# Convolutional tokens, cross-attention to a context, and capacity-limited switch expert layer

A Trainium2 kernel in raw Bass, and a series of changes to it. Each change is traced through the code, then its result is given.

The kernel turns 64 sequences into convolution tokens, normalises them, attends to a 1024-entry context, routes every token to one of 16 experts and writes the result to `out`. Each engine runs its own program: a setup part, a software pipeline over 32 groups of two sequences in which the stages of several groups overlap, and an expert phase over pairs of experts with two `ex`, `etok` and `eout` buffers. The pipeline stores a pass-through value for every token in `out` and scatters the routed rows into `slots_dram`. The expert phase loads each expert's region, multiplies it on the tensor engine from high and low parts, finishes it on the vector engine and scatters it to `out` from GPSIMD. Ordering between engines is by explicit semaphores, whose thresholds in the pipeline and the expert phase are mostly computed from the group or expert index, and the eight PSUM banks are reused across these phases.

## The inputs

The reference program's inputs, by name, type and shape:

~~~text
x: float32 [64, 250, 64]
L0_tok_W0: float32 [128, 256]
L0_tok_b0: float32 [128]
L0_tok_W1: float32 [128, 512]
L0_tok_b1: float32 [128]
L0_tok_W2: float32 [128, 1024]
L0_tok_b2: float32 [128]
L0_tok_pos: float32 [1, 250, 128]
L0_attn_context_embed: float32 [1024, 128]
L0_attn_Wq: float32 [128, 128]
L0_attn_bq: float32 [128]
L0_attn_Wk: float32 [128, 128]
L0_attn_bk: float32 [128]
L0_attn_Wv: float32 [128, 128]
L0_attn_bv: float32 [128]
L0_attn_Wo: float32 [128, 128]
L0_attn_bo: float32 [128]
L0_ffn_switch_w: float32 [16, 128]
L0_ffn_switch_b: float32 [16]
L0_ffn_expert_w: float32 [16, 128, 128]
L0_ffn_expert_b: float32 [16, 128]
~~~

## The kernel

This version passes the check below. Parts that the changes do not touch are left out, as marked.

~~~python
from contextlib import ExitStack
import concourse.bass as bass
from concourse import mybir
BATCH, SEQ, CH = 64, 250, 64
D = 128
TAPS = (4, 8, 16)
LEN = SEQ - max(TAPS) + 1
SLOTS = LEN + 1
TILE = SLOTS // 2
NT = 4
GROUPS = BATCH // 2
COLS = NT * TILE
GTOK = 2 * LEN
PAIRS = max(TAPS) // 2
CTX = 1024
NC = CTX // 128
SCALE = float(D) ** -0.5
EPS = 1e-5
E = 16
NTOK = BATCH * LEN
CAP = int(1.2 * NTOK / E)
ET = -(-CAP // 128)
REGION = ET * 128
ROW = 272
XN0, H20, PR, TOK = 0, 128, 256, 257
FAR = 1.0e6
VW = 2 * D + 2
UNROLL = 4
LAST_LAG = 3
RING = 4
class Tau:
    def __init__(self, i, c):
        self.i, self.c = i, c
    def at(self, lag, k=1, off=0):
        const = k * (self.c - lag) + off
        return const if self.i is None else self.i * (UNROLL * k) + const
    def halves(self, lag, k, off=0):
        const = k * ((self.c - lag) // 2) + off
        return const if self.i is None else self.i * (UNROLL // 2 * k) + const
    def slot(self, lag, n):
        return (self.c - lag) % n
    def has(self, lag):
        return self.i is not None or 0 <= self.c - lag < GROUPS
    def peeled(self):
        return self.i is None
def wait(eng, sem, value):
    if isinstance(value, int) and value <= 0:
        return
    eng.wait_ge(sem, value)
def pipeline(eng, step):
    for c in range(LAST_LAG):
        step(Tau(None, c))
    with eng.Fori(0, (GROUPS - 1 - LAST_LAG) // UNROLL) as i:
        for c in range(LAST_LAG, LAST_LAG + UNROLL):
            step(Tau(i, c))
    for c in range(GROUPS - 1, GROUPS + LAST_LAG):
        step(Tau(None, c))
def expert_pairs(eng, body):
    body(0)
    with eng.Fori(1, E // 2) as i:
        body(i)
class Chain:
    def __init__(self, eng, sem, per_group):
        self.eng, self.sem, self.n, self.base, self.k = eng, sem, per_group, 0, 0
    def begin(self, tau, lag):
        self.base, self.k = tau.at(lag, self.n), 0
    def add(self, ins):
        ins.then_inc(self.sem, 1)
        self.k += 1
    def sync(self, back=0):
        self.eng.wait_ge(self.sem, self.base + (self.k - back))
    def end(self):
        assert self.k == self.n, (self.k, self.n)
def build(nc, x, w0, b0, w1, b1, w2, b2, pos, ctxe, wq, bq, wk, bk, wv, bv, wo, bo, sw, sbias, ew, eb, out):
    dt = mybir.dt
    f32, f32r, bf16, i32 = dt.float32, dt.float32r, dt.bfloat16, dt.int32
    ALU = mybir.AluOpType
    ACT = mybir.ActivationFunctionType
    X = mybir.AxisListType.X
    slots_dram = nc.dram_tensor("slots", (E * REGION, ROW), f32, kind="Internal").ap()
    out_rows = out.rearrange("b l d -> (b l) d")
    ctx = ExitStack()
    with ctx:
        def on(stack):
            return lambda name, shape, t=f32: stack.enter_context(nc.sbuf_tensor(name, shape, t))
        def sem(name):
            return ctx.enter_context(nc.semaphore(name))
# ... lines 88 to 174 left out
        bank = [ctx.enter_context(nc.psum_tensor(f"bank{k}", [128, 512], f32)) for k in range(8)]
        WA, WB, MAXB, SCB, PVB = bank[0], bank[1], bank[2:4], bank[4:6], bank[6:8]
# ... lines 177 to 184 left out
        score_ready, exp_ready, plo_ready = sem("score_ready"), sem("exp_ready"), sem("plo_ready")
        pv_ready, h2_ready = sem("pv_ready"), sem("h2_ready")
        var2_ready, rstd2_ready, shift2_ready, x2_ready = sem("var2_ready"), sem("rstd2_ready"), sem("shift2_ready"), sem("x2_ready")
        x2T_ready, x2hi_ready, x2lo_ready = sem("x2T_ready"), sem("x2hi_ready"), sem("x2lo_ready")
        logits_ready, logits_read, rel_ready, erel_ready = sem("logits_ready"), sem("logits_read"), sem("rel_ready"), sem("erel_ready")
        hot_ready, count_ready, count_read, row_ready = sem("hot_ready"), sem("count_ready"), sem("count_read"), sem("row_ready")
        out_ready = sem("out_ready")
        scattered = [sem(f"scattered{k}") for k in range(2)]
        stored = [sem(f"stored{k}") for k in range(2)]
        c_ln1, c_ln2, c_max, c_pv, c_rt1, c_rt2, c_out = (sem(n) for n in ("c_ln1", "c_ln2", "c_max", "c_pv", "c_rt1", "c_rt2", "c_out"))
        ld_ex = [sem(f"ld_ex{k}") for k in range(2)]
        exT_ready, exhi_ready, exlo_ready, ey_ready, ey_read, eout_ready, etok_ready = (sem(n) for n in ("exT_ready", "exhi_ready", "exlo_ready", "ey_ready", "ey_read", "eout_ready", "etok_ready"))
        ex_free = sem("ex_free")
        pool_passed = sem("pool_passed")
        final = [sem(f"final{k}") for k in range(2)]
        block = ctx.enter_context(nc.Block())
        marks = {}
        @block.vector
        def _(dve):
            v = nc.vector
            n_ev = [0]
            def seq(ins, mark=None):
                ins.then_inc(su_ev, 1)
                n_ev[0] += 1
                dve.wait_ge(su_ev, n_ev[0])
                if mark:
                    marks[mark] = n_ev[0]
            def split(hi, lo, src, mark=None):
                seq(v.tensor_copy(hi, src))
                seq(v.tensor_tensor(lo, src, hi.bitcast(f32), ALU.subtract), mark)
            seq(v.memset(posb[:, :, :], 0.0))
            seq(v.memset(x_hi[:, :, SEQ - 1].bitcast(f32), 0.0))
            seq(v.memset(x_lo[:, :, SEQ - 1].bitcast(f32), 0.0))
            seq(v.memset(xn[:, :, 0], 1.0))
            seq(v.memset(row[0][:, :, :], 0.0))
            seq(v.memset(row[1][:, :, :], 0.0))
            seq(v.memset(hot[:, NT, :], 0.0))
            dve.wait_ge(consts, 3)
            seq(v.tensor_copy(ident_b[:, :], ident[:, :]))
            dve.wait_ge(ld_conv, 48)
            n1, n0 = TAPS[1] * CH, TAPS[0] * CH
            seq(v.tensor_tensor(w_raw[:, 0:n1], w_raw[:, 0:n1], w_raw1[:, :], ALU.add))
            seq(v.tensor_tensor(w_raw[:, 0:n0], w_raw[:, 0:n0], w_raw0[:, :], ALU.add))
            seq(v.tensor_scalar(w_raw[:, :], w_raw[:, :], 1.0 / 3, None, ALU.mult), "taps")
            dve.wait_ge(su_pe, 1)
            for half in range(2):
                cols = slice(half * 512, (half + 1) * 512)
                split(conv_hi[:, cols], conv_lo[:, cols], bank[half][:, :], "conv")
            dve.wait_ge(ld_pos, 80)
            seq(v.tensor_tensor(b_raw[:, 0, :], b_raw[:, 0, :], b_raw[:, 1, :], ALU.add))
# ... lines 235 to 265 left out
            for half in range(2):
                js = slice(half * 4, half * 4 + 4)
                seq(v.tensor_tensor(val_f[:, js, :], bank[4 + half][:, :].rearrange("p (j c) -> p j c", c=D), bo4, ALU.add), "val_f")
            split(val3[:, :, 0:D], val3[:, :, D + 2:VW], val_f[:, :, :])
            seq(v.memset(val3[:, :, D].bitcast(f32), 1.0))
            seq(v.memset(val3[:, :, D + 1].bitcast(f32), 0.0))
            for q in range(4):
                dve.wait_ge(su_pe, 9 + q)
                cols = slice(q * 512, (q + 1) * 512)
                split(ew_hi[:, cols], ew_lo[:, cols], bank[(6 + q) % 8][:, :], f"ew{q}")
            dve.wait_ge(consts, 10)
            dve.wait_ge(ld_moe, 80)
            seq(v.tensor_scalar(base[:, :], code[:, 0, :], -float(REGION), float(E * REGION - 1), ALU.mult, ALU.add), "setup")
            ln1, ln2 = Chain(dve, c_ln1, 6), Chain(dve, c_ln2, 6)
            mx, pv = Chain(dve, c_max, 2), Chain(dve, c_pv, 2 * NT)
            rt1, rt2 = Chain(dve, c_rt1, 7), Chain(dve, c_rt2, 8)
            def x_low(tau, lag):
                dve.wait_ge(xhi_ready, tau.at(lag, 1, 1))
                cols = (slice(None), slice(None), slice(0, SEQ - 1))
                v.tensor_tensor(x_lo[cols], WA[:, 0:2 * SEQ].rearrange("p (b s) -> p b s", b=2)[cols],
                                x_hi[cols].bitcast(f32), ALU.subtract).then_inc(xlo_ready, 1)
            def stats(src, st, tmp, chain, ready, tau, lag):
                for t in range(NT):
                    ins = v.bn_stats(st[:, t, :], src[:, t, :])
                chain.add(ins)
                chain.sync()
                chain.add(v.tensor_tensor(tmp[:, 0, :], st[:, :, 1], st[:, :, 4], ALU.add))
                chain.add(v.tensor_tensor(tmp[:, 1, :], st[:, :, 1], st[:, :, 4], ALU.subtract))
                chain.add(v.tensor_tensor(tmp[:, 2, :], st[:, :, 2], st[:, :, 5], ALU.add))
                chain.sync(1)
                chain.add(v.tensor_tensor(tmp[:, 3, :], tmp[:, 1, :], tmp[:, 1, :], ALU.mult))
                chain.sync()
                chain.add(v.scalar_tensor_tensor(tmp[:, 4, :], tmp[:, 2, :], 4.0 / D, tmp[:, 3, :], ALU.mult, ALU.add))
                chain.sync()
                v.tensor_scalar(tmp[:, 5, :], tmp[:, 4, :], 0.25, EPS, ALU.mult, ALU.add).then_inc(ready, 1)
                chain.end()
            def shift(tmp, rstd_ready, done, tau, lag):
                dve.wait_ge(rstd_ready, tau.at(lag, 1, 1))
                v.scalar_tensor_tensor(tmp[:, 7, :], tmp[:, 0, :], -0.5, tmp[:, 6, :], ALU.mult, ALU.mult).then_inc(done, 1)
            def maxima(tau, ks):
                for k in ks:
                    dve.wait_ge(half_ready, tau.at(1, 2 * NT, k + 1))
                    v.reduce_max(half_max[:, k // 2, k % 2:k % 2 + 1], MAXB[k % 2][0:TILE, :], X).then_inc(half_read, 1)
            def max_rows(tau):
                mx.begin(tau, 1)
                dve.wait_ge(half_read, tau.at(1, 2 * NT, 2 * NT))
                mx.add(v.tensor_tensor(row_max[:, :], half_max[:, :, 0], half_max[:, :, 1], ALU.max))
                mx.sync()
                mx.add(v.tensor_copy(max_hi[:, :], row_max[:, :]))
                mx.sync()
                v.tensor_tensor(max_lo[:, :], row_max[:, :], max_hi[:, :], ALU.subtract).then_inc(max_ready, 1)
                mx.end()
            def combine(tau, t):
                k, b = tau.slot(2, 2), PVB[t % 2]
                if t == 0:
                    pv.begin(tau, 2)
                    wait(dve, scattered[k], tau.halves(2, 64))
                dve.wait_ge(pv_ready, tau.at(2, NT, t + 1))
                pv.add(v.reciprocal(rden[:, t:t + 1], b[0:TILE, D:D + 1]))
# ... lines 325 to 381 left out
            def pass_through(tau):
                k = tau.slot(3, 2)
                wait(dve, stored[k], tau.halves(3, 32))
                dve.wait_ge(x2_ready, tau.at(3, 1, 1))
                for t in range(NT):
                    ins = v.scalar_tensor_tensor(out_b[k][:, t, :], row[k][:, t, XN0:XN0 + D], row[k][:, t, PR:PR + 1],
                                                 row[k][:, t, H20:H20 + D], ALU.mult, ALU.add)
                ins.then_inc(out_ready, 1)
            def step(tau):
                if tau.has(1):
                    maxima(tau, (0, 1))
                if tau.has(3):
                    dve.wait_ge(x2hi_ready, tau.at(3, 1, 1))
                    v.tensor_tensor(x2T_lo[:, :], WA[:, 0:COLS], x2T_hi[:, :].bitcast(f32), ALU.subtract).then_inc(x2lo_ready, 1)
                if tau.has(1):
                    maxima(tau, (2, 3, 4))
                if tau.has(3):
                    logits(tau)
                if tau.has(1):
                    maxima(tau, (5, 6, 7))
                    max_rows(tau)
                if tau.has(3):
                    one_hot(tau)
                if tau.has(2):
                    combine(tau, 0)
                if tau.has(0):
                    ln1.begin(tau, 0)
                    dve.wait_ge(htok_ready, tau.at(0, 1, 1))
                    tiles = WA[0:TILE, :].rearrange("p (b c) -> p b c", b=2)
                    hs = h[tau.slot(0, 4)]
                    pos2 = posb[:, :, :].rearrange("p a c -> p (a c)").unsqueeze(1).broadcast_to([TILE, 2, 2 * D])
                    v.tensor_tensor(hs[:, :, :].rearrange("p (b a) c -> p b (a c)", b=2), tiles, pos2, ALU.add).then_inc(h_ready, 1)
                    dve.wait_ge(h_ready, tau.at(0, 1, 1))
                    stats(hs, stats1, tmp1, ln1, var1_ready, tau, 0)
                if tau.has(2):
                    combine(tau, 1)
                if tau.has(0):
                    shift(tmp1, rstd1_ready, shift1_ready, tau, 0)
                if tau.has(2):
                    combine(tau, 2)
                if tau.has(3):
                    slots(tau)
                    pass_through(tau)
                if tau.has(2):
                    combine(tau, 3)
                    ln2.begin(tau, 2)
                    dve.wait_ge(h2_ready, tau.at(2, NT, NT))
                    stats(row[tau.slot(2, 2)][:, :, H20:H20 + D], stats2, tmp2, ln2, var2_ready, tau, 2)
                if tau.has(0):
                    dve.wait_ge(xnhi_ready, tau.at(0, 1, 1))
                    k = tau.slot(0, 2)
                    v.tensor_tensor(xnT_lo[k][:, :], WB[:, 0:COLS], xnT_hi[k][:, :].bitcast(f32), ALU.subtract).then_inc(xnlo_ready, 1)
                if tau.has(-1):
                    x_low(tau, -1)
                if tau.has(2):
                    shift(tmp2, rstd2_ready, shift2_ready, tau, 2)
            x_low(Tau(None, 0), 0)
            pipeline(dve, step)
            def expert_finish(i):
                for k in range(2):
                    e = i * 2 + k
                    dve.wait_ge(ld_ex[k], i * 16 + 16)
                    wait(dve, final[k], i * (16 * ET))
                    v.tensor_copy(etok[k][:, :], ex[k][:, :, TOK]).then_inc(etok_ready, 1)
                    for q in range(3):
                        cols = slice(q * 384, (q + 1) * 384)
                        dve.wait_ge(exhi_ready, i * 6 + (k * 3 + q + 1))
                        v.tensor_tensor(exT_lo[:, cols], bank[q][:, 0:384], exT_hi[:, cols].bitcast(f32),
                                        ALU.subtract).then_inc(exlo_ready, 1)
                    for q in range(3):
                        dve.wait_ge(ey_ready, i * 6 + (k * 3 + q + 1))
                        bias = eb_bc[:, bass.ds(e * D, D)].unsqueeze(1).broadcast_to([128, 3, D])
                        v.tensor_tensor(ey[:, q * 3:q * 3 + 3, :], bank[3 + q][:, 0:384].rearrange("p (t c) -> p t c", c=D),
                                        bias, ALU.add).then_inc(ey_read, 1)
                        dve.wait_ge(ey_read, i * 6 + (k * 3 + q + 1))
                        for t in range(q * 3, q * 3 + 3):
                            ins = v.scalar_tensor_tensor(eout[k][:, t, :], ey[:, t, :], ex[k][:, t, PR:PR + 1],
                                                         ex[k][:, t, H20:H20 + D], ALU.mult, ALU.add)
                            ins.then_inc(eout_ready, 1)
                    dve.wait_ge(eout_ready, i * (2 * ET) + (k + 1) * ET)
                    v.tensor_copy(rden[:, 0:1], rden[:, 0:1]).then_inc(ex_free, 1)
            expert_pairs(dve, expert_finish)
        @block.sync
        def _(sp):
            def load_x(g_tau, lag):
                k = g_tau.slot(lag, 2)
                wait(sp, xT_ready, g_tau.at(lag, 1, -1))
                o = g_tau.at(lag, 2 * SEQ * CH)
                a = bass.AP(x.tensor, o, [[CH, 128], [SEQ * CH, 2], [1, 2 * CH]])
                b = bass.AP(x.tensor, o + 128 * CH, [[CH, SEQ - 129], [SEQ * CH, 2], [1, 2 * CH]])
                sp.dma_start(x_in[k][:, :, 0, :], a).then_inc(ld_x[k], 16)
                sp.dma_start(x_in[k][0:SEQ - 129, :, 1, :], b).then_inc(ld_x[k], 16)
            sp.dma_start(w_raw[:, :], w2).then_inc(ld_conv, 16)
            sp.dma_start(w_raw1[:, :], w1).then_inc(ld_conv, 16)
            sp.dma_start(w_raw0[:, :], w0).then_inc(ld_conv, 16)
            load_x(Tau(None, 0), 0)
            sp.dma_start(ctx_s[:, :, :], ctxe.rearrange("(j p) d -> p j d", p=128)).then_inc(ld_attn, 16)
            for t, w in ((wq_s, wq), (wk_s, wk), (wv_s, wv), (wo_s, wo)):
                sp.dma_start(t[:, :], w).then_inc(ld_attn, 16)
            load_x(Tau(None, 1), 0)
            for half in range(2):
                es = slice(half * E // 2, (half + 1) * E // 2)
                sp.dma_start(ew_s[:, es, :], ew[es, :, :].rearrange("e f d -> f e d")).then_inc(ld_moe, 16)
            sp.dma_start(eb_bc[:, :], bass.AP(eb.tensor, 0, [[0, 128], [1, E * D]])).then_inc(ld_moe, 16)
            sp.wait_ge(consts, 3)
            for r in range(E * REGION // (128 * 3)):
                rows = slots_dram[r * 384:(r + 1) * 384, :].rearrange("(p a) c -> p a c", p=128)
                sp.dma_start(rows, blank[:, :, :]).then_inc(blanked, 16)
            def step(tau):
                if tau.has(-1) and (tau.i is not None or tau.c > 0):
                    load_x(tau, -1)
                if tau.has(3):
                    k = tau.slot(3, 2)
                    sp.wait_ge(out_ready, tau.at(3, 1, 1))
                    o = tau.at(3, GTOK * D)
                    for half, n in ((0, TILE), (1, TILE - 1)):
                        rows = bass.AP(out.tensor, o + half * TILE * D, [[D, n], [LEN * D, 2], [1, D]])
                        sp.dma_start(rows, out_b[k][0:n, half::2, :]).then_inc(stored[k], 16)
            pipeline(sp, step)
            for k in range(2):
                sp.wait_ge(scattered[k], 64 * GROUPS // 2)
            def load_expert(e, k, first):
                if not first:
                    sp.wait_ge(ex_free, e - 1)
                rows = bass.AP(slots_dram.tensor, e * (REGION * ROW), [[ROW, 128], [128 * ROW, ET], [1, ROW]])
                sp.dma_start(ex[k][:, :, :], rows).then_inc(ld_ex[k], 16)
            load_expert(0, 0, True)
            load_expert(1, 1, True)
            with sp.Fori(1, E // 2) as i:
                for k in range(2):
                    load_expert(i * 2 + k, k, False)
        @block.gpsimd
        def _(pool):
            g = nc.gpsimd
            g.memset(ident[:, :], 0.0).then_inc(c_out, 1)
            g.memset(tri[:, :], 1.0).then_inc(c_out, 1)
            g.memset(blank[:, :, :], 0.0).then_inc(c_out, 1)
            pool.wait_ge(c_out, 3)
            g.affine_select(out=ident[:, :], in_=ident[:, :], compare_op=ALU.not_equal, fill=1.0, base=0,
                            pattern=[[-1, 128]], channel_multiplier=1).then_inc(consts, 1)
            g.affine_select(out=tri[:, :], in_=tri[:, :], compare_op=ALU.is_ge, fill=0.0, base=0,
                            pattern=[[1, TILE]], channel_multiplier=-1).then_inc(consts, 1)
            g.memset(blank[:, :, TOK], FAR).then_inc(consts, 1)
            g.memset(ones_b[:, :], 1.0).then_inc(consts, 1)
            g.memset(minus_half[:, :], -0.5).then_inc(consts, 1)
            g.iota(code[:, :, :], [[0, NT], [-1, E]], base=E, channel_multiplier=0,
                   allow_small_or_imprecise_dtypes=True).then_inc(consts, 1)
            g.iota(token_of[:, :], [[LEN, 2], [TILE, 2]], base=-GTOK, channel_multiplier=1,
                   allow_small_or_imprecise_dtypes=True).then_inc(consts, 1)
            g.memset(no_token[:, :], 0.0).then_inc(consts, 1)
            pool.wait_ge(consts, 8)
            g.affine_select(out=no_token[:, :], in_=no_token[:, :], compare_op=ALU.is_gt, fill=FAR, base=TILE,
                            pattern=[[0, 2], [-1, 2]], channel_multiplier=-1).then_inc(consts, 1)
            g.affine_select(out=code_m[:, :, :], in_=code[:, :, :], compare_op=ALU.is_gt, fill=0.0, base=TILE,
                            pattern=[[0, 2], [-1, 2], [0, E]], channel_multiplier=-1).then_inc(consts, 1)
            pool.wait_ge(consts, 10)
            pool.wait_ge(blanked, 16 * (E * REGION // 384))
            def rstd(ready, tmp, done, tau, lag):
                pool.wait_ge(ready, tau.at(lag, 1, 1))
                g.tensor_tensor(tmp[:, 6, :], tmp[:, 5, :], minus_half[:, :], ALU.pow).then_inc(done, 1)
            def low_part(tau, j):
                pool.wait_ge(exp_ready, tau.at(1, NC, j + 1))
                k = tau.slot(1, 2)
                g.tensor_tensor(p_lo[k][:, j, :], p_f[j % RING][:, :], p_hi[k][:, j, :].bitcast(f32),
                                ALU.subtract).then_inc(plo_ready, 1)
            def scatter(tau, t):
                k = tau.slot(3, 2)
                pool.wait_ge(row_ready, tau.at(3, 1, 1))
                pool.sem_inc(pool_passed, 1)
                pool.indirect_dma_start(slots_dram[:, :], bass.IndirectOffsetOnAxis(ap=slot_i[k][:, t:t + 1], axis=0),
                                        row[k][:, t, :], None, bounds_check=E * REGION - 1,
                                        oob_is_err=False).then_inc(scattered[k], 16)
            def step(tau):
                if tau.has(0):
                    rstd(var1_ready, tmp1, rstd1_ready, tau, 0)
                if tau.has(1):
                    for j in range(4):
                        low_part(tau, j)
                if tau.has(3):
                    scatter(tau, 0)
                    scatter(tau, 1)
                if tau.has(1):
                    low_part(tau, 4)
                if tau.has(3):
                    scatter(tau, 2)
                    scatter(tau, 3)
                if tau.has(1):
                    low_part(tau, 5)
                if tau.has(2):
                    rstd(var2_ready, tmp2, rstd2_ready, tau, 2)
                if tau.has(1):
                    low_part(tau, 6)
                    low_part(tau, 7)
            pipeline(pool, step)
            for k in range(2):
                pool.wait_ge(stored[k], 32 * GROUPS // 2)
            def expert_scatter(i):
                for k in range(2):
                    pool.wait_ge(etok_ready, i * 2 + (k + 1))
                    pool.sem_inc(pool_passed, 1)
                    for t in range(ET):
                        pool.wait_ge(eout_ready, i * (2 * ET) + (k * ET + t + 1))
                        pool.sem_inc(pool_passed, 1)
                        pool.indirect_dma_start(out_rows, bass.IndirectOffsetOnAxis(ap=etok[k][:, t:t + 1], axis=0),
                                                eout[k][:, t, :], None, bounds_check=NTOK - 1,
                                                oob_is_err=False).then_inc(final[k], 16)
            expert_pairs(pool, expert_scatter)
            for k in range(2):
                pool.wait_ge(final[k], 16 * ET * (E // 2))
        @block.scalar
        def _(act):
            a = nc.scalar
            for k, (b, n) in enumerate(((b0, 0), (b1, 1), (b2, 2))):
                act.dma_start(b_raw[:, n, :], bass.AP(b.tensor, 0, [[0, TILE], [1, D]])).then_inc(ld_pos, 16)
            act.wait_ge(su_ev, 1)
            act.dma_start(posb[:, 0, :], pos[0, 0:TILE, :]).then_inc(ld_pos, 16)
            act.dma_start(posb[0:LEN - TILE, 1, :], pos[0, TILE:LEN, :]).then_inc(ld_pos, 16)
            for n, b in enumerate((bq, bk, bv)):
                act.dma_start(bcols[:, n:n + 1], b.rearrange("(p a) -> p a", a=1)).then_inc(ld_attn, 16)
            act.dma_start(bo_bc[:, :], bass.AP(bo.tensor, 0, [[0, 128], [1, D]])).then_inc(ld_attn, 16)
            act.dma_start(sw_s[:, :], sw).then_inc(ld_moe, 16)
            act.dma_start(sbias_bc[:, :], bass.AP(sbias.tensor, 0, [[0, TILE], [1, E]])).then_inc(ld_moe, 16)
            def x_high(tau, lag):
                act.wait_ge(xT_ready, tau.at(lag, 1, 1))
                a.activation(x_hi[:, :, 0:SEQ - 1], WA[:, 0:2 * SEQ].rearrange("p (b s) -> p b s", b=2)[:, :, 0:SEQ - 1],
                             ACT.Copy).then_inc(xhi_ready, 1)
            def exps(tau, j):
                k = tau.slot(1, 2)
                act.wait_ge(score_ready, tau.at(1, NC, j + 1))
                wait(act, plo_ready, tau.at(1, NC, j + 1 - RING))
                if j == 0:
                    wait(act, pv_ready, tau.at(3, NT, NT))
                s = SCB[j % 2][:, 0:COLS]
                a.activation(p_f[j % RING][:, :], s, ACT.Exp, bias=key_bias[:, j:j + 1], scale=SCALE)
                a.activation(p_hi[k][:, j, :], s, ACT.Exp, bias=key_bias[:, j:j + 1], scale=SCALE).then_inc(exp_ready, 1)
            def normalise(ready, src, tmp, dst, first, done, tau, lag):
                act.wait_ge(ready, tau.at(lag, 1, 1))
                for t in range(NT):
                    ins = a.activation(dst[:, t, first:D], src[:, t, first:D], ACT.Identity,
                                       bias=tmp[:, 7, t:t + 1], scale=tmp[:, 6, t:t + 1])
                ins.then_inc(done, 1)
            def step(tau):
                if tau.has(3):
                    act.wait_ge(x2T_ready, tau.at(3, 1, 1))
                    a.activation(x2T_hi[:, :], WA[:, 0:COLS], ACT.Copy).then_inc(x2hi_ready, 1)
                if tau.has(0):
                    act.wait_ge(conv_ready, tau.at(0, 1, 1))
                    a.activation(hT[:, :], WB[:, 0:COLS], ACT.Copy).then_inc(hT_ready, 1)
                if tau.has(3):
                    act.wait_ge(rel_ready, tau.at(3, 1, 1))
                    a.activation(erel[:, :, :], rel[:, :, :], ACT.Exp).then_inc(erel_ready, 1)
                if tau.has(1):
                    act.wait_ge(maxrow_ready, tau.at(1, 1, 1))
                    a.activation(xnT_hi[tau.slot(1, 2)][0:1, :], WB[0:1, 0:COLS], ACT.Copy,
                                 scale=-1.0).then_inc(shiftrow_ready, 1)
                    for j in range(3):
                        exps(tau, j)
                if tau.has(0):
                    normalise(shift1_ready, h[tau.slot(0, 4)], tmp1, xn, 1, xn_ready, tau, 0)
                if tau.has(1):
                    exps(tau, 3)
                    exps(tau, 4)
                if tau.has(0):
                    act.wait_ge(xnT_ready, tau.at(0, 1, 1))
                    a.activation(xnT_hi[tau.slot(0, 2)][:, :], WB[:, 0:COLS], ACT.Copy).then_inc(xnhi_ready, 1)
                if tau.has(1):
                    exps(tau, 5)
                if tau.has(-1):
                    x_high(tau, -1)
                if tau.has(1):
                    exps(tau, 6)
                if tau.has(2):
                    normalise(shift2_ready, row[tau.slot(2, 2)][:, :, H20:H20 + D], tmp2, row[tau.slot(2, 2)], 0,
                              x2_ready, tau, 2)
                if tau.has(1):
                    exps(tau, 7)
            act.wait_ge(su_ev, marks["setup"])
            x_high(Tau(None, 0), 0)
            pipeline(act, step)
            def expert_high(i):
                for n in range(6):
                    q = n % 3
                    act.wait_ge(exT_ready, i * 6 + (n + 1))
                    if q == 0:
                        wait(act, ey_ready, i * 6 + n)
                    a.activation(exT_hi[:, q * 384:(q + 1) * 384], bank[q][:, 0:384], ACT.Copy).then_inc(exhi_ready, 1)
            expert_pairs(act, expert_high)
        @block.tensor
        def _(pe):
            m, tp = nc.tensor.matmul, nc.tensor.transpose
            pe.wait_ge(consts, 3)
            pe.wait_ge(su_ev, marks["taps"])
            for j in range(PAIRS):
                ins = tp(bank[j // 4][:, (j % 4) * 128:(j % 4 + 1) * 128], w_raw[:, j * 128:(j + 1) * 128], ident[:, :])
            ins.then_inc(su_pe, 1)
            pe.wait_ge(ld_attn, 16 * 9)
            pe.wait_ge(ld_moe, 80)
            tp(bank[2][:, 0:D], wq_s[:, :], ident[:, :])
            tp(bank[2][:, D:D + E], sw_s[:, :], ident[0:E, 0:E]).then_inc(su_pe, 1)
            for j in range(NC):
                ins = tp(bank[3 + j // 4][:, (j % 4) * 128:(j % 4 + 1) * 128], ctx_s[:, j, :], ident[:, :])
            ins.then_inc(su_pe, 1)
            pe.wait_ge(su_ev, marks["ctxT"])
            for half in range(2):
                ins = m(bank[5 + half][:, :], wk_s[:, :], ctxT[:, half * 512:(half + 1) * 512], start=True, stop=True)
            ins.then_inc(su_pe, 1)
            for half in range(2):
                ins = m(bank[(7 + half) % 8][:, :], wv_s[:, :], ctxT[:, half * 512:(half + 1) * 512], start=True, stop=True)
            ins.then_inc(su_pe, 1)
# ... lines 691 to 707 left out
            def x_transposed(tau, lag):
                k = tau.slot(lag, 2)
                pe.wait_ge(ld_x[k], tau.halves(lag, 32, 32))
                for b in range(2):
                    tp(WA[:, b * SEQ:b * SEQ + 128], x_in[k][:, b, 0, :], ident[:, :])
                    ins = tp(WA[:, b * SEQ + 128:b * SEQ + SEQ - 1], x_in[k][0:SEQ - 129, b, 1, :],
                             ident[0:SEQ - 129, 0:SEQ - 129])
                ins.then_inc(xT_ready, 1)
            def conv(pairs):
                for j in pairs:
                    for w, xx in ((conv_hi, x_hi), (conv_hi, x_lo), (conv_lo, x_hi)):
                        ins = m(WB[:, 0:COLS], w[:, j * D:(j + 1) * D], xx[:, :, 2 * j:2 * j + SLOTS],
                                start=(j == 0 and w is conv_hi and xx is x_hi), stop=(j == PAIRS - 1 and w is conv_lo))
                return ins
            def tiles_transposed(src, dst, n):
                for t in range(NT):
                    ins = tp(dst(t), src(t), ident[0:n, 0:n])
                return ins
            def max_pass(tau, ks):
                q = tau.slot(1, 2)
                for k in ks:
                    wait(pe, half_read, tau.at(1, 2 * NT, k - 1))
                    t, c = k // 2, k % 2
                    m(MAXB[c][0:TILE, :], xnT_hi[q][:, t * TILE:(t + 1) * TILE], key_max[:, c * 512:(c + 1) * 512],
                      start=True, stop=True).then_inc(half_ready, 1)
            def score(tau, j):
                q = tau.slot(1, 2)
                wait(pe, exp_ready, tau.at(1, NC, j - 1))
                if j == 0:
                    pe.wait_ge(shiftrow_ready, tau.at(1, 1, 1))
                    pe.wait_ge(xnlo_ready, tau.at(1, 1, 1))
                b, ks = SCB[j % 2][:, 0:COLS], slice(j * 128, (j + 1) * 128)
                m(b, key_hi[:, ks], xnT_hi[q][:, :], start=True, stop=False)
                m(b, key_hi[:, ks], xnT_lo[q][:, :], start=False, stop=False)
                m(b, key_lo[:, ks], xnT_hi[q][:, :], start=False, stop=True).then_inc(score_ready, 1)
            def p_times_v(tau, t, js):
                q, b = tau.slot(2, 2), PVB[t % 2]
                if js[0] == 0:
                    wait(pe, h2_ready, tau.at(2, NT, t - 1))
                    if t == 0:
                        pe.wait_ge(exp_ready, tau.at(2, NC, NC))
# ... lines 749 to 755 left out
            def max_row(tau):
                pe.wait_ge(max_ready, tau.at(1, 1, 1))
                if tau.has(0):
                    pe.wait_ge(hT_ready, tau.at(0, 1, 1))
                else:
                    pe.wait_ge(xnlo_ready, GROUPS)
                for t in range(NT):
                    o = WB[0:1, t * TILE:(t + 1) * TILE]
                    m(o, max_hi[:, t:t + 1], ident_b[0:TILE, 0:TILE], start=True, stop=False)
                    ins = m(o, max_lo[:, t:t + 1], ident_b[0:TILE, 0:TILE], start=False, stop=True)
                ins.then_inc(maxrow_ready, 1)
            def step(tau):
# ... lines 768 to 781 left out
                if tau.has(0):
                    pe.wait_ge(xhi_ready, tau.at(0, 1, 1))
                    pe.wait_ge(xlo_ready, tau.at(0, 1, 1))
                    wait(pe, xnlo_ready, tau.at(0))
                    conv(range(PAIRS // 2))
                if tau.has(3):
# ... lines 788 to 804 left out
                if tau.has(0):
                    pe.wait_ge(hT_ready, tau.at(0, 1, 1))
                    wait(pe, rel_ready, tau.at(3, 1, 1))
                    tiles_transposed(lambda t: hT[:, t * TILE:(t + 1) * TILE], lambda t: WA[0:TILE, t * D:(t + 1) * D],
                                     128).then_inc(htok_ready, 1)
# ... lines 810 to 817 left out
                if tau.has(3):
                    pe.wait_ge(hot_ready, tau.at(3, 1, 1))
                    pe.wait_ge(consts, 10)
                    if tau.has(0):
                        pe.wait_ge(h_ready, tau.at(0, 1, 1))
# ... lines 823 to 841 left out
                if tau.has(0):
                    pe.wait_ge(xn_ready, tau.at(0, 1, 1))
                    wait(pe, shiftrow_ready, tau.at(0))
                    tiles_transposed(lambda t: xn[:, t, :], lambda t: WB[:, t * TILE:(t + 1) * TILE],
                                     TILE).then_inc(xnT_ready, 1)
                if tau.has(1):
                    score(tau, 5)
                if tau.has(-1):
                    pe.wait_ge(h_ready, tau.at(0, 1, 1))
                    wait(pe, count_read, tau.at(3, 1, 1))
                    x_transposed(tau, -1)
                if tau.has(1):
                    score(tau, 6)
                    score(tau, 7)
            pe.wait_ge(su_ev, marks["setup"])
            x_transposed(Tau(None, 0), 0)
            pipeline(pe, step)
            def expert_products(i):
                for k in range(2):
                    pe.wait_ge(ld_ex[k], i * 16 + 16)
                    wait(pe, exlo_ready, i * 6 + k * 3)
                    for q in range(3):
                        for t in range(3):
                            ins = tp(bank[q][:, t * 128:(t + 1) * 128], ex[k][:, q * 3 + t, XN0:XN0 + D], ident[:, :])
                        ins.then_inc(exT_ready, 1)
                    wait(pe, ey_read, i * 6 + k * 3)
                    for q in range(3):
                        pe.wait_ge(exlo_ready, i * 6 + (k * 3 + q + 1))
                        for t in range(3):
                            rows = slice((q * 3 + t) * 128, (q * 3 + t + 1) * 128)
                            o = bank[3 + q][:, t * 128:(t + 1) * 128]
                            w = bass.ds(i * (2 * D) + k * D, D)
                            m(o, exT_hi[:, rows], ew_hi[:, w], start=True, stop=False)
                            m(o, exT_lo[:, rows], ew_hi[:, w], start=False, stop=False)
                            ins = m(o, exT_hi[:, rows], ew_lo[:, w], start=False, stop=True)
                        ins.then_inc(ey_ready, 1)
            expert_pairs(pe, expert_products)
_INS = ["x", "L0_tok_W0", "L0_tok_b0", "L0_tok_W1", "L0_tok_b1", "L0_tok_W2", "L0_tok_b2", "L0_tok_pos",
        "L0_attn_context_embed", "L0_attn_Wq", "L0_attn_bq", "L0_attn_Wk", "L0_attn_bk", "L0_attn_Wv", "L0_attn_bv",
        "L0_attn_Wo", "L0_attn_bo", "L0_ffn_switch_w", "L0_ffn_switch_b", "L0_ffn_expert_w", "L0_ffn_expert_b"]
def kernel(**inputs):
    import numpy as np
    import concourse.bacc as bacc
    from concourse.bass_utils import run_bass_kernel_spmd
    nc = bacc.Bacc("TRN2", target_bir_lowering=False, num_devices=1)
    arrays, args = {}, []
    for name in _INS:
        a = np.ascontiguousarray(inputs[name])
        arrays[f"in_{name}"] = a
        args.append(nc.dram_tensor(f"in_{name}", a.shape, mybir.dt.from_np(a.dtype), kind="ExternalInput").ap())
    args.append(nc.dram_tensor("out", (BATCH, LEN, D), mybir.dt.float32, kind="ExternalOutput").ap())
# ... lines 893 to 895 left out
~~~

## The check

Each version is built for the chip and then run in the instruction-level simulator with its race detector on. The run must end, and the outputs must be finite and agree with the reference within bounds. A version can fail by a data race (a PSUM bank conflict among them), a semaphore race, a deadlock, NaN or inf, wrong values, a read of memory that it has not written, or a refusal by the build. The simulator fills memory that was never written with NaN and refuses most reads of bytes that still belong to an earlier tile.

## Change 1, to the kernel above

~~~diff
--- before.py
+++ after.py
@@ -55,10 +55,6 @@
             step(Tau(i, c))
     for c in range(GROUPS - 1, GROUPS + LAST_LAG):
         step(Tau(None, c))
-def expert_pairs(eng, body):
-    body(0)
-    with eng.Fori(1, E // 2) as i:
-        body(i)
 class Chain:
     def __init__(self, eng, sem, per_group):
         self.eng, self.sem, self.n, self.base, self.k = eng, sem, per_group, 0, 0
@@ -195,7 +191,6 @@
         ld_ex = [sem(f"ld_ex{k}") for k in range(2)]
         exT_ready, exhi_ready, exlo_ready, ey_ready, ey_read, eout_ready, etok_ready = (sem(n) for n in ("exT_ready", "exhi_ready", "exlo_ready", "ey_ready", "ey_read", "eout_ready", "etok_ready"))
         ex_free = sem("ex_free")
-        pool_passed = sem("pool_passed")
         final = [sem(f"final{k}") for k in range(2)]
         block = ctx.enter_context(nc.Block())
         marks = {}
@@ -437,11 +432,11 @@
                     shift(tmp2, rstd2_ready, shift2_ready, tau, 2)
             x_low(Tau(None, 0), 0)
             pipeline(dve, step)
-            def expert_finish(i):
+            with dve.Fori(0, E // 2) as i:
                 for k in range(2):
                     e = i * 2 + k
                     dve.wait_ge(ld_ex[k], i * 16 + 16)
-                    wait(dve, final[k], i * (16 * ET))
+                    dve.wait_ge(final[k], i * (16 * ET))
                     v.tensor_copy(etok[k][:, :], ex[k][:, :, TOK]).then_inc(etok_ready, 1)
                     for q in range(3):
                         cols = slice(q * 384, (q + 1) * 384)
@@ -460,7 +455,6 @@
                             ins.then_inc(eout_ready, 1)
                     dve.wait_ge(eout_ready, i * (2 * ET) + (k + 1) * ET)
                     v.tensor_copy(rden[:, 0:1], rden[:, 0:1]).then_inc(ex_free, 1)
-            expert_pairs(dve, expert_finish)
         @block.sync
         def _(sp):
             def load_x(g_tau, lag):
@@ -547,7 +541,7 @@
             def scatter(tau, t):
                 k = tau.slot(3, 2)
                 pool.wait_ge(row_ready, tau.at(3, 1, 1))
-                pool.sem_inc(pool_passed, 1)
+                pool.wait_ge(consts, 10)
                 pool.indirect_dma_start(slots_dram[:, :], bass.IndirectOffsetOnAxis(ap=slot_i[k][:, t:t + 1], axis=0),
                                         row[k][:, t, :], None, bounds_check=E * REGION - 1,
                                         oob_is_err=False).then_inc(scattered[k], 16)
@@ -575,17 +569,15 @@
             pipeline(pool, step)
             for k in range(2):
                 pool.wait_ge(stored[k], 32 * GROUPS // 2)
-            def expert_scatter(i):
+            with pool.Fori(0, E // 2) as i:
                 for k in range(2):
                     pool.wait_ge(etok_ready, i * 2 + (k + 1))
-                    pool.sem_inc(pool_passed, 1)
                     for t in range(ET):
                         pool.wait_ge(eout_ready, i * (2 * ET) + (k * ET + t + 1))
-                        pool.sem_inc(pool_passed, 1)
+                        pool.wait_ge(consts, 10)
                         pool.indirect_dma_start(out_rows, bass.IndirectOffsetOnAxis(ap=etok[k][:, t:t + 1], axis=0),
                                                 eout[k][:, t, :], None, bounds_check=NTOK - 1,
                                                 oob_is_err=False).then_inc(final[k], 16)
-            expert_pairs(pool, expert_scatter)
             for k in range(2):
                 pool.wait_ge(final[k], 16 * ET * (E // 2))
         @block.scalar
@@ -658,14 +650,12 @@
             act.wait_ge(su_ev, marks["setup"])
             x_high(Tau(None, 0), 0)
             pipeline(act, step)
-            def expert_high(i):
-                for n in range(6):
-                    q = n % 3
-                    act.wait_ge(exT_ready, i * 6 + (n + 1))
+            with act.Fori(0, E) as e:
+                for q in range(3):
+                    act.wait_ge(exT_ready, e * 3 + (q + 1))
                     if q == 0:
-                        wait(act, ey_ready, i * 6 + n)
+                        act.wait_ge(ey_ready, e * 3)
                     a.activation(exT_hi[:, q * 384:(q + 1) * 384], bank[q][:, 0:384], ACT.Copy).then_inc(exhi_ready, 1)
-            expert_pairs(act, expert_high)
         @block.tensor
         def _(pe):
             m, tp = nc.tensor.matmul, nc.tensor.transpose
@@ -856,15 +846,15 @@
             pe.wait_ge(su_ev, marks["setup"])
             x_transposed(Tau(None, 0), 0)
             pipeline(pe, step)
-            def expert_products(i):
+            with pe.Fori(0, E // 2) as i:
                 for k in range(2):
                     pe.wait_ge(ld_ex[k], i * 16 + 16)
-                    wait(pe, exlo_ready, i * 6 + k * 3)
+                    pe.wait_ge(exlo_ready, i * 6 + k * 3)
                     for q in range(3):
                         for t in range(3):
                             ins = tp(bank[q][:, t * 128:(t + 1) * 128], ex[k][:, q * 3 + t, XN0:XN0 + D], ident[:, :])
                         ins.then_inc(exT_ready, 1)
-                    wait(pe, ey_read, i * 6 + k * 3)
+                    pe.wait_ge(ey_read, i * 6 + k * 3)
                     for q in range(3):
                         pe.wait_ge(exlo_ready, i * 6 + (k * 3 + q + 1))
                         for t in range(3):
@@ -875,7 +865,6 @@
                             m(o, exT_lo[:, rows], ew_hi[:, w], start=False, stop=False)
                             ins = m(o, exT_hi[:, rows], ew_lo[:, w], start=False, stop=True)
                         ins.then_inc(ey_ready, 1)
-            expert_pairs(pe, expert_products)
 _INS = ["x", "L0_tok_W0", "L0_tok_b0", "L0_tok_W1", "L0_tok_b1", "L0_tok_W2", "L0_tok_b2", "L0_tok_pos",
         "L0_attn_context_embed", "L0_attn_Wq", "L0_attn_bq", "L0_attn_Wk", "L0_attn_bk", "L0_attn_Wv", "L0_attn_bv",
         "L0_attn_Wo", "L0_attn_bo", "L0_ffn_switch_w", "L0_ffn_switch_b", "L0_ffn_expert_w", "L0_ffn_expert_b"]
~~~

The change drops `expert_pairs` for plain `Fori` loops on the vector, GPSIMD, scalar and tensor engines, and replaces the `pool_passed` increments with waits on `consts` or nothing. Two things are to be checked: whether every expert-loop threshold has the right value in each iteration, including the first, and whether each `indirect_dma_start` stays ordered after the writes of the `row`, `slot_i`, `etok` and `eout` data it reads.

Each expert adds 3 to `exT_ready`, `exhi_ready`, `exlo_ready`, `ey_ready` and `ey_read`, 9 to `eout_ready` (`ET` is 9) and 1 to `etok_ready`. The bases `i * 6`, `i * (2 * ET)` and `i * 2` equal what earlier pairs added, and the scalar loop's `e * 3` equals what earlier experts added. `final[k]` gains 9 × 16 = 144 per pair, so `i * (16 * ET)` is what earlier pairs added. For the first expert the reuse waits on `final[k]`, `exlo_ready`, `ey_read` and `ey_ready` compare with 0 and pass. Eight pairs or sixteen experts both give 48 scalar copies, so every threshold fits.

The scatters keep `pool.wait_ge(row_ready, tau.at(3, 1, 1))`, and the expert scatters keep their waits on `etok_ready` and `eout_ready`. The Trainium skill's page "DMA: Bandwidth & Descriptors" says that the issuing sequencer performs such a wait before dispatch, so each still holds its transfer back.

No printed line waits on `pool_passed`. `consts` is incremented ten times, and GPSIMD waits for 10 before `pipeline`, so the added waits pass at once and remove no ordering.

Verdict: it passes the check.

Result: the version passed the check.

## Change 2, to the kernel above

~~~diff
--- before.py
+++ after.py
@@ -658,14 +658,12 @@
             act.wait_ge(su_ev, marks["setup"])
             x_high(Tau(None, 0), 0)
             pipeline(act, step)
-            def expert_high(i):
-                for n in range(6):
-                    q = n % 3
-                    act.wait_ge(exT_ready, i * 6 + (n + 1))
+            with act.Fori(0, E) as e:
+                for q in range(3):
+                    act.wait_ge(exT_ready, e * 3 + (q + 1))
                     if q == 0:
-                        wait(act, ey_ready, i * 6 + n)
+                        act.wait_ge(ey_ready, e * 3)
                     a.activation(exT_hi[:, q * 384:(q + 1) * 384], bank[q][:, 0:384], ACT.Copy).then_inc(exhi_ready, 1)
-            expert_pairs(act, expert_high)
         @block.tensor
         def _(pe):
             m, tp = nc.tensor.matmul, nc.tensor.transpose
~~~

The change rewrites the scalar engine's expert phase as one `Fori` over all `E` experts with three copies each, while the vector, GPSIMD and tensor engines keep `expert_pairs`. Two things are to be checked: whether the `exT_ready` thresholds `e * 3 + (q + 1)` match the tensor engine's increments, and whether `act.wait_ge(ey_ready, e * 3)` passes for the first expert and protects `exT_hi` from early overwriting for the later ones.

In `expert_products` the tensor engine adds 1 to `exT_ready` after each of three transposed parts, so for expert n = 2i + k the increments are 3n + 1 to 3n + 3. The scalar loop runs e from 0 to 15 and waits for `e * 3 + (q + 1)`, the same numbers in the same order. It makes 16 × 3 = 48 copies into `exT_hi` and 48 increments of `exhi_ready`, which is what the vector engine's `i * 6 + (k * 3 + q + 1)` counts through eight pairs.

For the first expert the wait compares `ey_ready` with 0 and passes. `ey_ready` also grows by 3 per expert, on the last matmul of each part, so `e * 3` means that experts 0 to e − 1 have used all their columns of `exT_hi`. The Trainium skill's page "TensorE: Matmul & The Clock Gate" says that matmuls complete in program order, so that increment covers the earlier ones. The vector engine's reads of `exT_hi` are covered too, since those matmuls waited for `exlo_ready`.

The tensor engine issues the products of expert e − 1 before the transposes of expert e, and those products wait for nothing that the scalar engine does for expert e, so the new wait closes no circle.

Verdict: it passes the check.

Result: the version passed the check.

## Change 3, on top of change 1

~~~diff
--- before.py
+++ after.py
@@ -189,7 +189,7 @@
         stored = [sem(f"stored{k}") for k in range(2)]
         c_ln1, c_ln2, c_max, c_pv, c_rt1, c_rt2, c_out = (sem(n) for n in ("c_ln1", "c_ln2", "c_max", "c_pv", "c_rt1", "c_rt2", "c_out"))
         ld_ex = [sem(f"ld_ex{k}") for k in range(2)]
-        exT_ready, exhi_ready, exlo_ready, ey_ready, ey_read, eout_ready, etok_ready = (sem(n) for n in ("exT_ready", "exhi_ready", "exlo_ready", "ey_ready", "ey_read", "eout_ready", "etok_ready"))
+        exT_ready, exhi_ready, exlo_ready, ey_ready, ey_read, eout_ready, etok_ready, c_ex = (sem(n) for n in ("exT_ready", "exhi_ready", "exlo_ready", "ey_ready", "ey_read", "eout_ready", "etok_ready", "c_ex"))
         ex_free = sem("ex_free")
         final = [sem(f"final{k}") for k in range(2)]
         block = ctx.enter_context(nc.Block())
@@ -214,8 +214,6 @@
             seq(v.memset(row[0][:, :, :], 0.0))
             seq(v.memset(row[1][:, :, :], 0.0))
             seq(v.memset(hot[:, NT, :], 0.0))
-            dve.wait_ge(consts, 3)
-            seq(v.tensor_copy(ident_b[:, :], ident[:, :]))
             dve.wait_ge(ld_conv, 48)
             n1, n0 = TAPS[1] * CH, TAPS[0] * CH
             seq(v.tensor_tensor(w_raw[:, 0:n1], w_raw[:, 0:n1], w_raw1[:, :], ALU.add))
@@ -269,9 +267,9 @@
                 cols = slice(q * 512, (q + 1) * 512)
                 split(ew_hi[:, cols], ew_lo[:, cols], bank[(6 + q) % 8][:, :], f"ew{q}")
             dve.wait_ge(consts, 10)
-            dve.wait_ge(ld_moe, 80)
+            dve.wait_ge(ld_moe, 64)
             seq(v.tensor_scalar(base[:, :], code[:, 0, :], -float(REGION), float(E * REGION - 1), ALU.mult, ALU.add), "setup")
-            ln1, ln2 = Chain(dve, c_ln1, 6), Chain(dve, c_ln2, 6)
+            ln1, ln2 = Chain(dve, c_ln1, 9), Chain(dve, c_ln2, 9)
             mx, pv = Chain(dve, c_max, 2), Chain(dve, c_pv, 2 * NT)
             rt1, rt2 = Chain(dve, c_rt1, 7), Chain(dve, c_rt2, 8)
             def x_low(tau, lag):
@@ -293,7 +291,6 @@
                 chain.add(v.scalar_tensor_tensor(tmp[:, 4, :], tmp[:, 2, :], 4.0 / D, tmp[:, 3, :], ALU.mult, ALU.add))
                 chain.sync()
                 v.tensor_scalar(tmp[:, 5, :], tmp[:, 4, :], 0.25, EPS, ALU.mult, ALU.add).then_inc(ready, 1)
-                chain.end()
             def shift(tmp, rstd_ready, done, tau, lag):
                 dve.wait_ge(rstd_ready, tau.at(lag, 1, 1))
                 v.scalar_tensor_tensor(tmp[:, 7, :], tmp[:, 0, :], -0.5, tmp[:, 6, :], ALU.mult, ALU.mult).then_inc(done, 1)
@@ -432,6 +429,7 @@
                     shift(tmp2, rstd2_ready, shift2_ready, tau, 2)
             x_low(Tau(None, 0), 0)
             pipeline(dve, step)
+            exc = Chain(dve, c_ex, ET)
             with dve.Fori(0, E // 2) as i:
                 for k in range(2):
                     e = i * 2 + k
@@ -473,9 +471,7 @@
             for t, w in ((wq_s, wq), (wk_s, wk), (wv_s, wv), (wo_s, wo)):
                 sp.dma_start(t[:, :], w).then_inc(ld_attn, 16)
             load_x(Tau(None, 1), 0)
-            for half in range(2):
-                es = slice(half * E // 2, (half + 1) * E // 2)
-                sp.dma_start(ew_s[:, es, :], ew[es, :, :].rearrange("e f d -> f e d")).then_inc(ld_moe, 16)
+            sp.dma_start(ew_s[:, :, :], ew.rearrange("e f d -> f e d")).then_inc(ld_moe, 16)
             sp.dma_start(eb_bc[:, :], bass.AP(eb.tensor, 0, [[0, 128], [1, E * D]])).then_inc(ld_moe, 16)
             sp.wait_ge(consts, 3)
             for r in range(E * REGION // (128 * 3)):
@@ -665,7 +661,7 @@
                 ins = tp(bank[j // 4][:, (j % 4) * 128:(j % 4 + 1) * 128], w_raw[:, j * 128:(j + 1) * 128], ident[:, :])
             ins.then_inc(su_pe, 1)
             pe.wait_ge(ld_attn, 16 * 9)
-            pe.wait_ge(ld_moe, 80)
+            pe.wait_ge(ld_moe, 64)
             tp(bank[2][:, 0:D], wq_s[:, :], ident[:, :])
             tp(bank[2][:, D:D + E], sw_s[:, :], ident[0:E, 0:E]).then_inc(su_pe, 1)
             for j in range(NC):
@@ -854,9 +850,9 @@
                         for t in range(3):
                             ins = tp(bank[q][:, t * 128:(t + 1) * 128], ex[k][:, q * 3 + t, XN0:XN0 + D], ident[:, :])
                         ins.then_inc(exT_ready, 1)
-                    pe.wait_ge(ey_read, i * 6 + k * 3)
                     for q in range(3):
                         pe.wait_ge(exlo_ready, i * 6 + (k * 3 + q + 1))
+                        wait(pe, ey_read, i * 6 + (k * 3 + q - 2))
                         for t in range(3):
                             rows = slice((q * 3 + t) * 128, (q * 3 + t + 1) * 128)
                             o = bank[3 + q][:, t * 128:(t + 1) * 128]
~~~

The change merges the two `ew_s` loads, lowers `ld_moe` waits to 64, moves the `ey_read` wait inside the loop, removes the `ident_b` copy and `chain.end()`, declares `ln1` and `ln2` with 9, and adds an unused chain. Two things are to be checked: whether `ident_b` holds the identity when `max_row` reads it, and whether `c_ln1` and `c_ln2` reach each group's thresholds in `stats`.

The only printed write of `ident_b` is `seq(v.tensor_copy(ident_b[:, :], ident[:, :]))`, which the diff removes. `max_row` uses `ident_b[0:TILE, 0:TILE]` as the moving operand of eight matmuls per group. For group 0 it waits for `max_ready` at 1 and `hT_ready` at 2, and neither wait concerns `ident_b`. It reads memory that nothing has written, so the row of maxima in `WB` is built from undefined values.

`stats` makes six `chain.add` calls, while `Chain(dve, c_ln1, 9)` moves the base by 9 per group. Group 0 waits for 1, 3, 5 and 6 and passes. Group 1 starts at base 9 and asks for 10 when the count is 6 + 1 = 7, so the vector engine would stop there. `c_ln2` has the same mismatch for group 1, two steps later, and with `chain.end()` gone nothing asserts it.

The `ident_b` read comes first. In that step `max_rows` signals `max_ready` before `ln1.begin`, and `hT_ready` comes from the convolution. The scalar engine needs `maxrow_ready` before it normalises group 1, so `max_row` does not depend on group 1's statistics.

Verdict: it reads memory that it has not written, or goes out of bounds.

Result: the version read memory that it had not written, or went out of bounds.

~~~text
RuntimeError: Attempt to read data for sbuf tensor ident_b (id: 7) accessed memory that's uninitialized
~~~
